# Pre-norm block with masked dense layer, attention and clustered feed-forward passes

A Trainium2 kernel in raw Bass, and a series of changes to it. Each change is traced through the code, then its result is given.

`schedule()` emits one list of steps, and each engine's stream walks that list in order and issues its own part of every step. Most matrix products run on TensorE as three float32r products of a high and a low part; transposes rotate over four PSUM banks `t_bank` and products over four banks `m_bank`. ScalarE evacuates banks and normalises rows, VectorE forms low parts, statistics and residual sums, Pool finishes `rstd` and does masking and bias work, and the sync stream loads inputs and stores results. Counting semaphores order the streams: `t_done`, `t_hi` and `t_free` for transposes, `m_done`, `m_act` and `m_dve` for products, with wait values computed from positions in the list. `y_tok` doubles as staging space for raw weights, biases and Gelu results before its tiles receive the feed-forward outputs.

## The inputs

The reference program's inputs, by name, type and shape:

~~~text
L0_attn_a_x: float32 [4, 512, 512]
L0_attn_a_w1: float32 [512, 512]
L0_attn_a_w2: float32 [512, 512]
L0_attn_a_b2: float32 [512]
L0_attn_a_sparse_mask: float32 [512, 512]
L0_attn_b_Wqkv: float32 [512, 384]
L0_attn_b_bqkv: float32 [384]
L0_attn_b_Wo: float32 [128, 512]
L0_attn_b_bo: float32 [512]
L0_ffn_weight: float32 [512, 512]
L0_ffn_bias: float32 [512]
L0_ffn_centroids: float32 [64, 512]
L0_ffn_assignments: int32 [512]
~~~

## The kernel

This version passes the check below.

~~~python
from contextlib import ExitStack
import concourse.bass as bass
from concourse import mybir
F32 = mybir.dt.float32
F32R = mybir.dt.float32r
I32 = mybir.dt.int32
ALU = mybir.AluOpType
ACT = mybir.ActivationFunctionType
AX = mybir.AxisListType
P = 128
NB, S, D = 4, 512, 512
TPB = S // P
NT = NB * TPB
KC = D // P
DH = D // 4
NC = 64
EPS = 1e-5
THRESHOLD = 0.01
INV_TEMPERATURE = 10.0
SCALE = float(DH) ** -0.5
T_BANKS = 4
M_BANKS = 4
FREED_BY_VECTOR = ("attn", "q", "k", "pv", "wo")
def schedule():
    o = []
    def step(*s):
        o.append(s)
    def transposed(what, b, t):
        step("T", what, b, t)
        step("lo", what, b, t)
    def residual(what, stage, b, t):
        step(what, "", b, t)
        step("stats", stage, b, t)
    for c in range(KC):
        step("T", "w2", 0, c)
        step("w1", "", 0, c)
        step("lo", "w2", 0, c)
    for t in range(TPB):
        step("M", "attn", 0, t)
        step("mask_attn", "", 0, t)
        if t:
            step("split_attn", "", 0, t - 1)
            step("norm", 1, 0, t - 1)
        step("stats", 1, 0, t)
    step("T", "x1", 0, 0)
    step("split_attn", "", 0, TPB - 1)
    step("norm", 1, 0, TPB - 1)
    step("lo", "x1", 0, 0)
    for t in range(1, TPB):
        transposed("x1", 0, t)
    step("onehot", "", 0, 0)
    for t in range(TPB):
        step("T", "ffn", 0, t)
        if t >= 2:
            step("T", "x1", 1, t - 2)
        step("M", "y1", 0, t)
        if t:
            residual("x1", 2, 0, t - 1)
        step("lo", "ffn", 0, t)
        if t >= 2:
            step("lo", "x1", 1, t - 2)
        step("stats", 1, 1, t)
        if t:
            step("norm", 1, 1, t - 1)
            if t >= 2:
                step("norm", 2, 0, t - 2)
    transposed("cen", 0, 0)
    for b in range(1, NB):
        for t in range(TPB):
            jobs = []
            if b == 1 and t < 2:
                jobs.append(("x1", 1, t + 2))
            if b == 1 or t + 1 < TPB:
                jobs.append(("x2", b - 1, t + (b > 1)))
            for job in jobs:
                step("T", *job)
            step("M", "y1", b, t)
            if t:
                residual("x1", 2, b, t - 1)
            elif b == 1:
                residual("x1", 2, 0, TPB - 1)
            for job in jobs:
                step("lo", *job)
            if b == 1 and t == 0:
                step("norm", 1, 1, TPB - 1)
                step("norm", 2, 0, TPB - 2)
            elif b == 1 and t == 1:
                step("norm", 2, 0, TPB - 1)
            elif t >= 2:
                step("norm", 2, b, t - 2)
            if b + 1 < NB:
                step("stats", 1, b + 1, t)
                if t:
                    step("norm", 1, b + 1, t - 1)
        step("M", "cl2", b - 1, 0)
        residual("x1", 2, b, TPB - 1)
        step("norm", 2, b, TPB - 2)
        if b + 1 < NB:
            step("norm", 1, b + 1, TPB - 1)
            for t in range(TPB):
                step("T", "x1", b + 1, t)
                if t == TPB - 1:
                    step("T", "x2", b, 0)
                step("M", "dn2", b - 1, t)
                if t == 0:
                    step("norm", 2, b, TPB - 1)
                step("lo", "x1", b + 1, t)
                if t == TPB - 1:
                    step("lo", "x2", b, 0)
                if t == 0:
                    step("T", "tc2", b - 1, 0)
                    step("logit2", "", b - 1, 0)
                if t == 2:
                    step("prob2", "", b - 1, 0)
    clustered(step, transposed, 2)
    for t in range(TPB):
        step("masked", "x2", 0, t)
    for t in range(TPB):
        residual("x2", 3, 0, t)
        if t:
            step("norm", 3, 0, t - 1)
            transposed("x3", 0, t - 1)
    step("norm", 3, 0, TPB - 1)
    transposed("x3", 0, TPB - 1)
    for b in range(NB):
        step("M", "q", b, 0)
        if b:
            residual("x3", 4, b - 1, TPB - 1)
            step("norm", 4, b - 1, TPB - 2)
            transposed("x4", b - 1, 0)
        step("M", "k", b, 0)
        step("lo_q", "", b, 0)
        if b:
            step("norm", 4, b - 1, TPB - 1)
            transposed("x4", b - 1, 1)
        step("M", "v", b, 0)
        step("lo_k", "", b, 0)
        if b + 1 < NB:
            for t in range(TPB):
                step("bias_o", "", b, t)
                step("masked", "x2", b + 1, t)
        else:
            for t in range(TPB):
                step("bias_o", "", b, t)
        if b:
            transposed("x4", b - 1, 2)
            transposed("x4", b - 1, 3)
        for t in range(TPB):
            step("M", "sc", b, t)
            step("exp", "", b, t)
            if t == 1:
                transposed("v", b, 0)
        if b:
            step("M", "cl4", b - 1, 0)
        if b + 1 < NB:
            residual("x2", 3, b + 1, 0)
        for t in range(TPB):
            step("T", "p", b, t)
            if b + 1 < NB and t >= 2:
                step("T", "x3", b + 1, t - 2)
            if b and (b < NB - 1 or t < 1) and t < TPB - 1:
                step("M", "dn4", b - 1, t)
            step("lo", "p", b, t)
            if b + 1 < NB:
                if t >= 2:
                    step("lo", "x3", b + 1, t - 2)
                step("norm", 3, b + 1, t)
                if t + 1 < TPB:
                    residual("x2", 3, b + 1, t + 1)
            if b and t == 0:
                step("T", "tc4", b - 1, 0)
            if b and t == 0:
                step("logit4", "", b - 1, 0)
            if b and t == 2:
                step("prob4", "", b - 1, 0)
        step("M", "pv", b, 0)
        if b + 1 < NB:
            step("T", "x3", b + 1, TPB - 2)
            if b:
                step("M", "dn4", b - 1, TPB - 1)
            step("lo", "x3", b + 1, TPB - 2)
        step("lo_o", "", b, 0)
        if b + 1 < NB:
            step("T", "x3", b + 1, TPB - 1)
        for t in range(TPB):
            step("M", "wo", b, t)
        if b + 1 < NB:
            step("lo", "x3", b + 1, TPB - 1)
        for t in range(TPB - 1):
            residual("x3", 4, b, t)
            if t:
                step("norm", 4, b, t - 1)
    step("M", "dn4", NB - 2, 1)
    residual("x3", 4, NB - 1, TPB - 1)
    step("norm", 4, NB - 1, TPB - 2)
    clustered(step, transposed, 4)
    outs = [divmod(n if n < NT - 2 * TPB else n + TPB if n < NT - TPB else n - TPB, TPB) for n in range(NT)]
    for out in outs:
        step("masked", "out", *out)
        step("out", "", *out)
    return o
def clustered(step, transposed, stage):
    b, what = NB - 1, f"x{stage}"
    dense, clusters = f"dn{stage}", f"cl{stage}"
    for t in range(TPB):
        if t < 2 and stage == 2:
            step("M", dense, b - 1, t)
        if t == 0:
            step("norm", stage, b, TPB - 1)
        transposed(what, b, t)
        if stage == 2 and t == 0:
            step("T", "tc2", b - 1, 0)
            step("logit2", "", b - 1, 0)
        if stage == 2 and t == 1:
            step("prob2", "", b - 1, 0)
    step("M", clusters, b, 0)
    step("M", dense, b, 0)
    step("T", f"tc{stage}", b, 0)
    step(f"logit{stage}", "", b, 0)
    step("M", dense, b, 1)
    step(f"prob{stage}", "", b, 0)
    step("M", dense, b, 2)
    step(f"best{stage}", "", 0, 0)
    step("M", dense, b, 3)
    step(f"mask{stage}", "", 0, 0)
    step("M", dense, b - 1, 2)
    step("M", dense, b - 1, 3)
def masked_by_vector(kind, b, t):
    return b * TPB + t < TPB and t % 2 == 0 if kind == "x2" else t % TPB == 2
def program(nc, x_d, w1_d, w2_d, b2_d, sparse_d, wqkv_d, bqkv_d, wo_d, bo_d, ffn_d, fb_d, cen_d,
            assign_d, out_d):
    STEPS = schedule()
    T_AT = {}
    M_AT = {}
    for s in STEPS:
        if s[0] == "T":
            T_AT[s[1:]] = len(T_AT)
        if s[0] in ("best2", "best4"):
            T_AT[s[0], 0, 0] = len(T_AT)
        if s[0] in ("mask2", "mask4"):
            M_AT[s[0], 0, 0] = len(M_AT)
        if s[0] == "M":
            M_AT[s[1:]] = len(M_AT)
    M_JOBS = list(M_AT)
    STAT_AT = {s[1:]: n for n, s in enumerate([s for s in STEPS if s[0] == "stats"])}
    MASK_AT = {s[1:]: n for n, s in enumerate([s for s in STEPS if s[0] == "masked" and not masked_by_vector(*s[1:])])}
    BIAS_AT = {s[2:]: n for n, s in enumerate([s for s in STEPS if s[0] == "bias_o"])}
    NORM_AT = {s[1:]: n for n, s in enumerate([s for s in STEPS if s[0] == "norm"])}
    HI_JOBS = [j for j in T_AT if j[0] not in ("tc2", "tc4", "best2", "best4")]
    HI_AT = {j: n for n, j in enumerate(HI_JOBS)}
    SOFT = [(s[0][-1], s[2]) for s in STEPS if s[0] in ("logit2", "logit4")]
    assert list(T_AT.values()) == [T_AT[j] for j in [
        (s[1:] if s[0] == "lo" else ("tc" + s[0][-1], s[2], 0) if s[0] in ("logit2", "logit4") else (s[0], 0, 0))
        for s in STEPS if s[0] in ("lo", "logit2", "logit4", "best2", "best4")]]
    ctx = ExitStack()
    with ctx:
        def sb(name, shape, dt=F32):
            return ctx.enter_context(nc.sbuf_tensor(name, shape, dt))
        def sem(name):
            return ctx.enter_context(nc.semaphore(name))
        x_tok = sb("x_tok", [P, NT, D])
        y_tok = sb("y_tok", [P, NT, D])
        odd_hi = sb("odd_hi", [P, KC, S], F32R)
        odd_lo = sb("odd_lo", [P, KC, S], F32R)
        even_hi = sb("even_hi", [P, KC, S], F32R)
        even_lo = sb("even_lo", [P, KC, S], F32R)
        xn_odd = sb("xn_odd", [P, TPB, D])
        xn_even = sb("xn_even", [P, TPB, D])
        w2_raw = sb("w2_raw", [P, KC, D])
        w1_raw = y_tok[:, KC:2 * KC, :]
        ffn_raw = w2_raw
        w1_hi, w1_lo = even_hi, even_lo
        w2t_hi = sb("w2t_hi", [P, KC, D], F32R)
        w2t_lo = sb("w2t_lo", [P, KC, D], F32R)
        pt_hi, pt_lo = w2t_hi, w2t_lo
        sparse = y_tok[:, NT - 2 * KC:NT - KC, :]
        attn_f = y_tok[:, NT - KC:NT, :]
        attn_hi = sb("attn_hi", [P, KC, D], F32R)
        attn_lo = sb("attn_lo", [P, KC, D], F32R)
        ffn_hi = sb("ffn_hi", [P, KC, D], F32R)
        ffn_lo = sb("ffn_lo", [P, KC, D], F32R)
        cen_hl = sb("cen_hl", [P, KC, 2 * NC], F32R)
        wqkv_raw = y_tok[:, 2 * KC:3 * KC, 0:3 * DH]
        wo_raw = y_tok[:, NT - 3, :]
        wqkv_hi = sb("wqkv_hi", [P, KC, 3 * DH], F32R)
        wqkv_lo = sb("wqkv_lo", [P, KC, 3 * DH], F32R)
        wo_hi = sb("wo_hi", [P, D], F32R)
        wo_lo = sb("wo_lo", [P, D], F32R)
        p_tok = w2_raw
        gelu = y_tok[:, NT - 2:NT, :]
        q_hi = attn_hi[:, 0, :]
        q_lo = attn_hi[:, 1, :]
        k_hi = attn_hi[:, 2, :]
        k_lo = attn_hi[:, 3, :]
        v_hi = attn_lo[:, 0, :]
        v_lo = attn_lo[:, 1, :]
        o_hi = attn_lo[:, 2, :]
        o_lo = attn_lo[:, 3, :]
        vt = sb("vt", [P, S])
        lg = sb("lg", [P, S])
        cen_raw = lg[0:NC, :]
        cl = sb("cl", [P, TPB, NC])
        ce = sb("ce", [P, TPB, NC])
        best = sb("best", [P, TPB, NC])
        best1 = sb("best1", [P, NC])
        onehot = sb("onehot", [P, D], F32R)
        assign = y_tok[:, 2, :].bitcast(I32)
        cluster = sb("cluster", [P, 1])
        csel = sb("csel", [P, P], F32R)
        csel1 = sb("csel1", [NC, 1])
        rows = sb("rows", [P, D])
        ident = sb("ident", [P, P])
        ones = sb("ones", [P, P], F32R)
        bias1 = sb("bias1", [P, D], F32R)
        bias2 = sb("bias2", [P, D], F32R)
        bias_raw = y_tok[0:33, 0:2, :]
        bqkv = sb("bqkv", [P, 3])
        bo = sb("bo", [P, D])
        half = sb("half", [P, 1])
        st = sb("st", [P, 2, 6])
        mv = sb("mv", [P, 4 * NT, 2])
        ve = sb("ve", [P, 4 * NT])
        rstd = sb("rstd", [P, 4 * NT])
        nbias = sb("nbias", [P, 4 * NT])
        mx = sb("mx", [P, NT])
        nmx = sb("nmx", [P, NT])
        den = sb("den", [P, NT])
        rden = sb("rden", [P, NT])
        cmx = sb("cmx", [P, TPB])
        csum = sb("csum", [P, TPB])
        crec = sb("crec", [P, TPB])
        qsel = sb("qsel", [P, 2, NT])
        t_bank = [ctx.enter_context(nc.psum_tensor(f"t_bank{i}", [P, 512], F32)) for i in range(T_BANKS)]
        m_bank = [ctx.enter_context(nc.psum_tensor(f"m_bank{i}", [P, 512], F32)) for i in range(M_BANKS)]
        ld = {k: sem("ld_" + k) for k in ("w2", "w1", "sparse", "x0", "x1", "x2", "x3", "ffn", "cen",
                                          "wqkv", "wo", "small", "bias")}
        consts = sem("consts")
        t_done = sem("t_done")
        t_hi = sem("t_hi")
        t_free = sem("t_free")
        m_done = sem("m_done")
        m_act = sem("m_act")
        m_dve = sem("m_dve")
        m_hi = sem("m_hi")
        stats_done = sem("stats_done")
        rstd_done = sem("rstd_done")
        norm_done = sem("norm_done")
        w1_hi_done = sem("w1_hi_done")
        w1_split = sem("w1_split")
        attn_hi_done = sem("attn_hi_done")
        attn_split = sem("attn_split")
        bias_split = sem("bias_split")
        late_split = sem("late_split")
        x1_done = sem("x1_done")
        x2_done = sem("x2_done")
        out_done = sem("out_done")
        bo_added = sem("bo_added")
        y_masked = sem("y_masked")
        max_done = sem("max_done")
        c_shift = sem("c_shift")
        c_exp = sem("c_exp")
        csel_done = sem("csel_done")
        best_done = sem("best_done")
        onehot_done = sem("onehot_done")
        chain = sem("chain")
        pchain = sem("pchain")
        stored = sem("stored")
        def m_freed(m):
            dve = M_JOBS[m][0] in FREED_BY_VECTOR
            n = sum((j[0] in FREED_BY_VECTOR) == dve for j in M_JOBS[:m + 1])
            return (m_dve if dve else m_act), n
        def feat(tensor, t):
            return tensor[:, :, t * P:(t + 1) * P]
        def clustered_in(b):
            return (odd_hi, odd_lo) if b == NB - 1 else (even_hi, even_lo)
        def f32(ap):
            return ap.bitcast(F32)
        def split_of(what, b, t):
            if what in ("x1", "x3"):
                return feat(odd_hi, t), feat(odd_lo, t)
            if what in ("x2", "x4"):
                hi, lo = clustered_in(b)
                return feat(hi, t), feat(lo, t)
            if what == "w2":
                return w2t_hi[:, t, :], w2t_lo[:, t, :]
            if what == "ffn":
                return ffn_hi[:, t, :], ffn_lo[:, t, :]
            if what == "cen":
                return cen_hl[:, :, 0:NC], cen_hl[:, :, NC:2 * NC]
            if what == "v":
                return v_hi, v_lo
            return feat(pt_hi, t), feat(pt_lo, t)
        def bank_view(what, bank):
            if what == "cen":
                return bank[:, 0:KC * NC].rearrange("p (k c) -> p k c", k=KC)
            if what in ("w2", "ffn", "v"):
                return bank[:, :]
            return bank[:, :].rearrange("p (k c) -> p k c", k=KC)
        block = ctx.enter_context(nc.Block())
        @block.sync
        def _(sp):
            rows_of = lambda d: d.rearrange("(c p) n -> p c n", p=P)
            def load_x(b):
                sp.dma_start(x_tok[:, b * TPB:(b + 1) * TPB, :], rows_of(x_d[b])).then_inc(ld[f"x{b}"], 16)
            sp.dma_start(w2_raw[:, :, :], rows_of(w2_d)).then_inc(ld["w2"], 16)
            sp.dma_start(w1_raw[:, :, :], rows_of(w1_d)).then_inc(ld["w1"], 16)
            load_x(0)
            sp.dma_start(sparse, rows_of(sparse_d)).then_inc(ld["sparse"], 16)
            sp.dma_start(cen_raw, cen_d).then_inc(ld["cen"], 16)
            sp.wait_ge(t_done, T_AT["w2", 0, KC - 1] + 1)
            sp.dma_start(ffn_raw[:, :, :], rows_of(ffn_d)).then_inc(ld["ffn"], 16)
            load_x(1)
            sp.wait_ge(attn_split, KC)
            sp.dma_start(wo_raw, wo_d).then_inc(ld["wo"], 16)
            sp.dma_start(wqkv_raw, rows_of(wqkv_d)).then_inc(ld["wqkv"], 16)
            load_x(2)
            load_x(3)
            outs = [b * TPB + t for kind, _, b, t in STEPS if kind == "out"]
            for at, n in enumerate(outs):
                sp.wait_ge(out_done, at + 1)
                sp.dma_start(out_d[n // TPB, (n % TPB) * P:(n % TPB + 1) * P, :], x_tok[:, n, :]).then_inc(stored, 16)
            sp.wait_ge(stored, 16 * NT)
        @block.gpsimd
        def _(pool):
            pchained = [0]
            def link(ins):
                pchained[0] += 1
                ins.then_inc(pchain, 1)
                pool.wait_ge(pchain, pchained[0])
            pool.memset(ident[:, :], 0.0).then_inc(pchain, 1)
            pchained[0] += 1
            pool.wait_ge(pchain, 1)
            pool.affine_select(out=ident[:, :], in_=ident[:, :], compare_op=ALU.not_equal, fill=1.0,
                               base=0, pattern=[[-1, P]], channel_multiplier=1).then_inc(consts, 1)
            pool.memset(half[:, :], -0.5).then_inc(consts, 1)
            pool.memset(f32(ones[:, :]), 1.0).then_inc(consts, 1)
            pool.memset(f32(bias1[:, :]), 0.0).then_inc(consts, 1)
            pool.memset(f32(bias2[:, :]), 0.0).then_inc(consts, 1)
            pool.memset(f32(csel[:, :]), 0.0).then_inc(consts, 1)
            pool.memset(best[:, :, :], 0.0).then_inc(consts, 1)
            pool.iota(cluster[:, :], pattern=[[0, 1]], base=0, channel_multiplier=1,
                      allow_small_or_imprecise_dtypes=True).then_inc(consts, 1)
            pool.wait_ge(ld["small"], 96)
            pool.wait_ge(consts, 8)
            for j, bias in enumerate((bias1, bias2)):
                link(pool.tensor_copy(bias[32:33, :], bias_raw[32:33, j, :]))
                link(pool.tensor_copy(bias[0:1, :], bias_raw[0:1, j, :]))
                pool.tensor_tensor(bias[32:33, :], bias_raw[32:33, j, :], f32(bias[32:33, :]),
                                   ALU.subtract).then_inc(bias_split, 1)
                pool.wait_ge(bias_split, j + 1)
            pieces = [("hi", c) for c in range(KC + 1)] + [("lo", c) for c in range(KC + 1)]
            def split_late(part, c):
                if (part, c) == ("hi", 0):
                    pool.wait_ge(ld["wqkv"], 16)
                    pool.wait_ge(ld["wo"], 16)
                if (part, c) == ("lo", 0):
                    pool.wait_ge(late_split, KC + 1)
                raw = wo_raw if c == KC else wqkv_raw[:, c, :]
                hi = wo_hi[:, :] if c == KC else wqkv_hi[:, c, :]
                lo = wo_lo[:, :] if c == KC else wqkv_lo[:, c, :]
                if part == "hi":
                    pool.tensor_copy(hi, raw).then_inc(late_split, 1)
                else:
                    pool.tensor_tensor(lo, raw, f32(hi), ALU.subtract).then_inc(late_split, 1)
            for kind, what, b, t in STEPS:
                n = b * TPB + t
                if kind == "stats":
                    at = STAT_AT[what, b, t]
                    i = (what - 1) * NT + n
                    pool.wait_ge(stats_done, at + 1)
                    link(pool.tensor_scalar(ve[:, i:i + 1], mv[:, i, 1:2], EPS, None, ALU.add))
                    link(pool.tensor_tensor(rstd[:, i:i + 1], ve[:, i:i + 1], half[:, :], ALU.pow))
                    pool.tensor_scalar(nbias[:, i:i + 1], mv[:, i, 0:1], rstd[:, i:i + 1], -1.0, ALU.mult,
                                       ALU.mult).then_inc(rstd_done, 1)
                    if (what == 2 and b >= 1 or what == 1 and b >= 2) and pieces:
                        split_late(*pieces.pop(0))
                elif kind == "masked" and (what, b, t) in MASK_AT:
                    last = "mask2" if what == "x2" else "mask4"
                    pool.wait_ge(*m_freed(M_AT[last, 0, 0]))
                    pool.wait_ge(*m_freed(M_AT["dn2" if what == "x2" else "dn4", b, t]))
                    pool.tensor_tensor(y_tok[:, n, :], y_tok[:, n, :], rows[:, :], ALU.mult).then_inc(y_masked, 1)
                elif kind == "bias_o":
                    pool.wait_ge(norm_done, NORM_AT[3, b, t] + 1)
                    if n == 0:
                        pool.wait_ge(ld["bias"], 16)
                    pool.tensor_tensor(x_tok[:, n, :], x_tok[:, n, :], bo[:, :], ALU.add).then_inc(bo_added, 1)
        @block.scalar
        def _(act):
            act.dma_start(bias_raw[0:1, 0, :], b2_d.rearrange("(a n) -> a n", a=1)).then_inc(ld["small"], 16)
            act.dma_start(bias_raw[32:33, 0, :], b2_d.rearrange("(a n) -> a n", a=1)).then_inc(ld["small"], 16)
            act.dma_start(bias_raw[0:1, 1, :], fb_d.rearrange("(a n) -> a n", a=1)).then_inc(ld["small"], 16)
            act.dma_start(bias_raw[32:33, 1, :], fb_d.rearrange("(a n) -> a n", a=1)).then_inc(ld["small"], 16)
            act.dma_start(bqkv[:, :], bqkv_d.rearrange("(j p) -> p j", p=P),
                          allow_slow_non_contiguous=True).then_inc(ld["small"], 16)
            act.dma_start(assign, assign_d.rearrange("(a n) -> a n", a=1).broadcast_to([P, D])).then_inc(ld["small"], 16)
            act.dma_start(bo[:, :], bo_d.rearrange("(a n) -> a n", a=1).broadcast_to([P, D])).then_inc(ld["bias"], 16)
            for kind, what, b, t in STEPS:
                n = b * TPB + t
                if kind == "w1":
                    if t == 0:
                        act.wait_ge(ld["w1"], 16)
                    act.activation(w1_hi[:, t, :], w1_raw[:, t, :], ACT.Copy).then_inc(w1_hi_done, 1)
                elif kind == "norm":
                    i = (what - 1) * NT + n
                    dst = (xn_odd, xn_even)[(what - 1) % 2]
                    act.wait_ge(rstd_done, STAT_AT[what, b, t] + 1)
                    if b:
                        act.wait_ge(t_done, T_AT[f"x{what}", b - 1, t] + 1)
                    elif what >= 3:
                        act.wait_ge(t_done, T_AT[f"x{what - 2}", NB - 1, t] + 1)
                    act.activation(dst[:, t, :], x_tok[:, n, :], ACT.Identity, bias=nbias[:, i:i + 1],
                                   scale=rstd[:, i:i + 1]).then_inc(norm_done, 1)
                elif kind == "T" and (what, b, t) in HI_AT:
                    j = T_AT[what, b, t]
                    act.wait_ge(t_done, j + 1)
                    if what == "x1" and b >= 1:
                        act.wait_ge(m_done, M_AT["y1", b - 1, t] + 1)
                    elif what == "x2" and b == NB - 1:
                        act.wait_ge(m_done, M_AT["y1", b, t] + 1)
                    elif what == "x2":
                        act.wait_ge(m_done, (M_AT["dn2", b - 1, t] if b else M_AT["attn", 0, KC - 1]) + 1)
                    elif what == "x3":
                        act.wait_ge(m_done, (M_AT["v", b - 1, 0] if b else M_AT["dn2", NB - 1, t]) + 1)
                    elif what == "x4" and b == NB - 1:
                        act.wait_ge(m_done, M_AT["v", b, 0] + 1)
                    elif what == "x4":
                        act.wait_ge(m_done, (M_AT["dn4", b - 1, t] if b else M_AT["dn2", NB - 2, t]) + 1)
                    elif what in ("p", "v") and b >= 1:
                        act.wait_ge(m_done, M_AT["pv", b - 1, 0] + 1)
                    elif what in ("p", "v"):
                        act.wait_ge(m_done, M_AT["y1", NB - 1, TPB - 1] + 1)
                    act.activation(split_of(what, b, t)[0], bank_view(what, t_bank[j % T_BANKS]), ACT.Copy).then_inc(t_hi, 1)
                elif kind == "split_attn":
                    act.wait_ge(*m_freed(M_AT["attn", 0, t]))
                    act.activation(attn_hi[:, t, :], attn_f[:, t, :], ACT.Copy).then_inc(attn_hi_done, 1)
                elif kind == "M" and what != "attn" and what != "wo":
                    m = M_AT[what, b, t]
                    bank = m_bank[m % M_BANKS]
                    if what != "sc":
                        act.wait_ge(m_done, m + 1)
                    if what == "y1":
                        if n >= 2:
                            act.wait_ge(x1_done, n - 1)
                        act.activation(gelu[:, n % 2, :], bank[:, :], ACT.Gelu).then_inc(m_act, 1)
                    elif what in ("dn2", "dn4"):
                        if what == "dn4":
                            act.wait_ge(x2_done, n + 1)
                        elif n == 2 * KC:
                            act.wait_ge(late_split, 2 * KC + 2)
                        elif n == NT - 2:
                            act.wait_ge(x1_done, NT)
                        act.activation(y_tok[:, n, :], bank[:, :], ACT.Copy).then_inc(m_act, 1)
                    elif what in ("cl2", "cl4"):
                        first = "tc2" if b or what == "cl2" else "tc2"
                        if what == "cl2" and b:
                            act.wait_ge(t_done, T_AT["tc2", b - 1, 0] + 1)
                        if what == "cl4":
                            act.wait_ge(t_done, (T_AT["tc4", b - 1, 0] if b else T_AT["tc2", NB - 1, 0]) + 1)
                        act.activation(lg[:, :], bank[:, :], ACT.Copy).then_inc(m_act, 1)
                    elif what in ("q", "k"):
                        if b:
                            act.wait_ge(m_done, M_AT["sc", b - 1, TPB - 1] + 1)
                        j = "qk".index(what)
                        if b == 0 and what == "q":
                            act.wait_ge(ld["small"], 96)
                        act.activation((q_hi, k_hi)[j], bank[:, :], ACT.Identity,
                                       bias=bqkv[:, j:j + 1]).then_inc(m_hi, 1)
                    elif what == "v":
                        if b:
                            act.wait_ge(t_done, T_AT["v", b - 1, 0] + 1)
                        else:
                            act.wait_ge(late_split, 2 * KC + 2)
                        act.activation(vt[:, :], bank[:, :], ACT.Identity, bias=bqkv[:, 2:3]).then_inc(m_act, 1)
                    elif what == "pv":
                        if b:
                            act.wait_ge(m_done, M_AT["wo", b - 1, TPB - 1] + 1)
                        act.activation(o_hi, bank[:, :], ACT.Copy).then_inc(m_hi, 1)
                elif kind == "exp":
                    m = M_AT["sc", b, t]
                    act.wait_ge(max_done, n + 1)
                    if b:
                        act.wait_ge(t_done, T_AT["p", b - 1, t] + 1)
                    act.activation(p_tok[:, t, :], m_bank[m % M_BANKS][:, :], ACT.Exp, bias=nmx[:, n:n + 1],
                                   scale=SCALE, accum_out=den[:, n:n + 1]).then_inc(m_act, 1)
                elif kind in ("logit2", "logit4"):
                    act.wait_ge(c_shift, SOFT.index((kind[-1], b)) + 1)
                    act.activation(ce[:, :, :], cl[:, :, :], ACT.Exp, scale=INV_TEMPERATURE).then_inc(c_exp, 1)
                elif kind in ("mask2", "mask4"):
                    m = M_AT[kind, 0, 0]
                    act.wait_ge(m_done, m + 1)
                    if kind == "mask4":
                        act.wait_ge(y_masked, sum(s[0] == "x2" for s in MASK_AT))
                        act.wait_ge(x2_done, NT)
                    act.activation(rows[:, :], m_bank[m % M_BANKS][:, :], ACT.Copy).then_inc(m_act, 1)
        @block.vector
        def _(dve):
            chained = [0]
            def link(ins):
                chained[0] += 1
                ins.then_inc(chain, 1)
                dve.wait_ge(chain, chained[0])
            for kind, what, b, t in STEPS:
                n = b * TPB + t
                if kind == "lo":
                    j = T_AT[what, b, t]
                    hi, lo = split_of(what, b, t)
                    dve.wait_ge(t_hi, HI_AT[what, b, t] + 1)
                    dve.tensor_tensor(lo, bank_view(what, t_bank[j % T_BANKS]), f32(hi), ALU.subtract).then_inc(t_free, 1)
                elif kind == "stats":
                    i = (what - 1) * NT + n
                    at = STAT_AT[what, b, t]
                    if what == 1:
                        dve.wait_ge(ld[f"x{b}"], 16)
                    elif what == 4:
                        dve.wait_ge(*m_freed(M_AT["wo", b, t]))
                    else:
                        dve.wait_ge((x1_done, x2_done)[what - 2], n + 1)
                    link(dve.bn_stats(st[:, at % 2, :], x_tok[:, n, :]))
                    dve.bn_aggr(mv[:, i, :], st[:, at % 2, :]).then_inc(stats_done, 1)
                elif kind == "w1":
                    dve.wait_ge(w1_hi_done, t + 1)
                    dve.tensor_tensor(w1_lo[:, t, :], w1_raw[:, t, :], f32(w1_hi[:, t, :]),
                                      ALU.subtract).then_inc(w1_split, 1)
                elif kind == "mask_attn":
                    m = M_AT["attn", 0, t]
                    if t == 0:
                        dve.wait_ge(ld["sparse"], 16)
                    dve.wait_ge(m_done, m + 1)
                    dve.tensor_tensor(attn_f[:, t, :], m_bank[m % M_BANKS][:, :], sparse[:, t, :],
                                      ALU.mult).then_inc(m_dve, 1)
                elif kind == "split_attn":
                    dve.wait_ge(attn_hi_done, t + 1)
                    dve.tensor_tensor(attn_lo[:, t, :], attn_f[:, t, :], f32(attn_hi[:, t, :]),
                                      ALU.subtract).then_inc(attn_split, 1)
                elif kind == "onehot":
                    dve.wait_ge(consts, 8)
                    dve.wait_ge(ld["small"], 96)
                    dve.tensor_scalar(onehot[:, :], assign, cluster[:, 0:1], None, ALU.is_equal)\
                       .then_inc(onehot_done, 1)
                elif kind == "x1":
                    dve.wait_ge(*m_freed(M_AT["y1", b, t]))
                    dve.tensor_tensor(x_tok[:, n, :], x_tok[:, n, :], gelu[:, n % 2, :], ALU.add).then_inc(x1_done, 1)
                elif kind in ("x2", "out"):
                    late = kind == "out"
                    if masked_by_vector(kind, b, t):
                        dve.wait_ge(*m_freed(M_AT["mask4" if late else "mask2", 0, 0]))
                        dve.wait_ge(*m_freed(M_AT["dn4" if late else "dn2", b, t]))
                        link(dve.tensor_tensor(y_tok[:, n, :], y_tok[:, n, :], rows[:, :], ALU.mult))
                    else:
                        dve.wait_ge(y_masked, MASK_AT[kind, b, t] + 1)
                    dve.scalar_tensor_tensor(out=x_tok[:, n, :], in0=y_tok[:, n, :], scalar=qsel[:, int(late), n:n + 1],
                                             in1=x_tok[:, n, :], op0=ALU.mult, op1=ALU.add)\
                       .then_inc(out_done if late else x2_done, 1)
                elif kind in ("lo_q", "lo_k"):
                    c = ("lo_q", "lo_k").index(kind)
                    m = M_AT["qk"[c], b, 0]
                    hi, lo = ((q_hi, q_lo), (k_hi, k_lo))[c]
                    dve.wait_ge(m_hi, 3 * b + c + 1)
                    dve.scalar_tensor_tensor(out=lo, in0=m_bank[m % M_BANKS][:, :], scalar=bqkv[:, c:c + 1],
                                             in1=f32(hi), op0=ALU.add, op1=ALU.subtract).then_inc(m_dve, 1)
                elif kind == "lo_o":
                    m = M_AT["pv", b, 0]
                    dve.wait_ge(m_hi, 3 * b + 3)
                    dve.tensor_tensor(o_lo, m_bank[m % M_BANKS][:, :], f32(o_hi), ALU.subtract).then_inc(m_dve, 1)
                elif kind == "exp":
                    m = M_AT["sc", b, t]
                    dve.wait_ge(m_done, m + 1)
                    link(dve.tensor_reduce(out=mx[:, n:n + 1], in_=m_bank[m % M_BANKS][:, :], op=ALU.max, axis=AX.X))
                    dve.tensor_scalar(nmx[:, n:n + 1], mx[:, n:n + 1], -SCALE, None, ALU.mult).then_inc(max_done, 1)
                elif kind == "x3":
                    m = M_AT["wo", b, t]
                    dve.wait_ge(*m_freed(M_AT["sc", b, t]))
                    link(dve.reciprocal(rden[:, n:n + 1], den[:, n:n + 1]))
                    dve.wait_ge(m_done, m + 1)
                    dve.wait_ge(bo_added, BIAS_AT[b, t] + 1)
                    dve.scalar_tensor_tensor(out=x_tok[:, n, :], in0=m_bank[m % M_BANKS][:, :],
                                             scalar=rden[:, n:n + 1], in1=x_tok[:, n, :],
                                             op0=ALU.mult, op1=ALU.add).then_inc(m_dve, 1)
                elif kind in ("logit2", "logit4"):
                    tc = T_AT["tc" + kind[-1], b, 0]
                    at = SOFT.index((kind[-1], b))
                    bank = t_bank[tc % T_BANKS][:, :].rearrange("p (t h c) -> p t c h", t=TPB, h=2)
                    dve.wait_ge(t_done, tc + 1)
                    if at:
                        dve.wait_ge(c_exp, at)
                    dve.tensor_reduce(out=cl[:, :, :], in_=bank, op=ALU.add, axis=AX.X).then_inc(t_free, 1)
                    dve.wait_ge(t_free, tc + 1)
                    link(dve.tensor_reduce(out=cmx[:, :], in_=cl[:, :, :], op=ALU.max, axis=AX.X))
                    dve.tensor_tensor(cl[:, :, :], cl[:, :, :], cmx[:, :].unsqueeze(2).broadcast_to([P, TPB, NC]),
                                      ALU.subtract).then_inc(c_shift, 1)
                elif kind in ("prob2", "prob4"):
                    at = SOFT.index((kind[-1], b))
                    late = kind == "prob4"
                    dve.wait_ge(c_exp, at + 1)
                    link(dve.tensor_reduce(out=csum[:, :], in_=ce[:, :, :], op=ALU.add, axis=AX.X))
                    link(dve.reciprocal(crec[:, :], csum[:, :]))
                    link(dve.tensor_tensor(cl[:, :, :], ce[:, :, :], crec[:, :].unsqueeze(2).broadcast_to([P, TPB, NC]),
                                           ALU.mult))
                    link(dve.tensor_reduce(out=cmx[:, :], in_=cl[:, :, :], op=ALU.max, axis=AX.X))
                    dve.tensor_scalar(qsel[:, int(late), b * TPB:(b + 1) * TPB], cmx[:, :], THRESHOLD, None, ALU.is_gt)
                    if late and b == 0:
                        link(dve.tensor_copy(best[:, :, :], cl[:, :, :]))
                    else:
                        link(dve.tensor_tensor(best[:, :, :], best[:, :, :], cl[:, :, :], ALU.max))
                elif kind in ("best2", "best4"):
                    tm = T_AT[kind, 0, 0]
                    dve.tensor_reduce(out=best1[:, :], in_=best[:, :, :].rearrange("p t c -> p c t"), op=ALU.max,
                                      axis=AX.X).then_inc(best_done, 1)
                    dve.wait_ge(t_done, tm + 1)
                    dve.tensor_reduce(out=csel1[:, :], in_=t_bank[tm % T_BANKS][0:NC, 0:P], op=ALU.max,
                                      axis=AX.X).then_inc(t_free, 1)
                    dve.wait_ge(t_free, tm + 1)
                    dve.tensor_scalar(csel[0:NC, :], csel1[:, :].broadcast_to([NC, P]), THRESHOLD, None,
                                      ALU.is_gt).then_inc(csel_done, 1)
        @block.tensor
        def _(pe):
            pe.wait_ge(consts, 8)
            def products(bank, pairs, bias=None, first=True, last=True):
                count = 3 * len(pairs) + (bias is not None)
                n = 0
                for (a_hi, a_lo), (w_hi, w_lo) in pairs:
                    for a, w in ((a_hi, w_hi), (a_lo, w_hi), (a_hi, w_lo)):
                        ins = pe.matmul(bank[:, :], a, w, start=(first and n == 0), stop=(last and n == count - 1))
                        n += 1
                if bias is not None:
                    ins = pe.matmul(bank[:, :], ones[:, :], bias[:, :], start=False, stop=True)
                return ins
            def t_free_for(j):
                if j >= T_BANKS:
                    pe.wait_ge(t_free, j - T_BANKS + 1)
                return t_bank[j % T_BANKS]
            def m_free_for(m):
                if m >= M_BANKS:
                    pe.wait_ge(*m_freed(m - M_BANKS))
                return m_bank[m % M_BANKS]
            def split_ready(what, b, t):
                pe.wait_ge(t_free, T_AT[what, b, t] + 1)
            for kind, what, b, t in STEPS:
                n = b * TPB + t
                if kind == "T":
                    j = T_AT[what, b, t]
                    bank = t_free_for(j)
                    if what in ("x1", "x2", "x3", "x4"):
                        stage = int(what[1])
                        src = (xn_odd, xn_even)[(stage - 1) % 2][:, t, :]
                        pe.wait_ge(norm_done, NORM_AT[stage, b, t] + 1)
                        blocks = [src[:, c * P:(c + 1) * P] for c in range(KC)]
                    elif what in ("w2", "ffn"):
                        raw = w2_raw if what == "w2" else ffn_raw
                        if t == 0:
                            pe.wait_ge(ld[what], 16)
                        blocks = [raw[:, c, t * P:(t + 1) * P] for c in range(KC)]
                    elif what == "cen":
                        pe.wait_ge(ld["cen"], 16)
                        blocks = [cen_raw[:, c * P:(c + 1) * P] for c in range(KC)]
                    elif what == "v":
                        pe.wait_ge(*m_freed(M_AT["v", b, 0]))
                        blocks = [vt[:, c * P:(c + 1) * P] for c in range(KC)]
                    elif what == "p":
                        pe.wait_ge(*m_freed(M_AT["sc", b, t]))
                        blocks = [p_tok[:, t, c * P:(c + 1) * P] for c in range(KC)]
                    else:
                        pe.wait_ge(*m_freed(M_AT["cl" + what[-1], b, 0]))
                        blocks = [lg[:, c * P:(c + 1) * P] for c in range(TPB)]
                    for c, blk in enumerate(blocks):
                        r = blk.shape[0]
                        ins = pe.transpose(bank[:, c * r:(c + 1) * r], blk, ident[0:r, 0:r])
                    ins.then_inc(t_done, 1)
                elif kind == "M":
                    m = M_AT[what, b, t]
                    bank = m_free_for(m)
                    cols = slice(t * P, (t + 1) * P)
                    if what == "attn":
                        for c in range(KC):
                            if t == 0:
                                pe.wait_ge(w1_split, c + 1)
                                split_ready("w2", 0, c)
                            ins = products(bank, [((w1_hi[:, c, cols], w1_lo[:, c, cols]),
                                                   (w2t_hi[:, c, :], w2t_lo[:, c, :]))], first=c == 0, last=c == KC - 1)
                    elif what == "y1":
                        if b == 0 and t == 0:
                            pe.wait_ge(attn_split, KC)
                            pe.wait_ge(bias_split, 2)
                        split_ready("x1", b, t)
                        ins = products(bank, [((odd_hi[:, c, cols], odd_lo[:, c, cols]),
                                               (attn_hi[:, c, :], attn_lo[:, c, :])) for c in range(KC)], bias1)
                    elif what in ("cl2", "cl4"):
                        if what == "cl2" and b == 0:
                            split_ready("cen", 0, 0)
                        split_ready("x" + what[-1], b, TPB - 1)
                        for c in range(KC):
                            for h, a in enumerate(clustered_in(b)):
                                ins = pe.matmul(bank[:, :], cen_hl[:, c, :], a[:, c, :],
                                                start=(c + h == 0), stop=(c == KC - 1 and h == 1))
                    elif what in ("dn2", "dn4"):
                        if what == "dn2" and n == 0:
                            split_ready("ffn", 0, KC - 1)
                        hi, lo = clustered_in(b)
                        ins = products(bank, [((hi[:, c, cols], lo[:, c, cols]),
                                               (ffn_hi[:, c, :], ffn_lo[:, c, :])) for c in range(KC)], bias2)
                    elif what in ("q", "k", "v"):
                        w = slice("qkv".index(what) * DH, ("qkv".index(what) + 1) * DH)
                        if b == 0 and what == "q":
                            pe.wait_ge(late_split, 2 * KC + 2)
                        if what == "q":
                            split_ready("x3", b, TPB - 1)
                        ins = products(bank, [((wqkv_hi[:, c, w], wqkv_lo[:, c, w]),
                                               (odd_hi[:, c, :], odd_lo[:, c, :])) for c in range(KC)])
                    elif what == "sc":
                        if t == 0:
                            pe.wait_ge(*m_freed(M_AT["k", b, 0]))
                        ins = products(bank, [((q_hi[:, cols], q_lo[:, cols]), (k_hi, k_lo))])
                    elif what == "pv":
                        split_ready("v", b, 0)
                        split_ready("p", b, TPB - 1)
                        ins = products(bank, [((v_hi[:, c * P:(c + 1) * P], v_lo[:, c * P:(c + 1) * P]),
                                               (pt_hi[:, c, :], pt_lo[:, c, :])) for c in range(KC)])
                    elif what == "wo":
                        if t == 0:
                            pe.wait_ge(*m_freed(M_AT["pv", b, 0]))
                        ins = products(bank, [((o_hi[:, cols], o_lo[:, cols]), (wo_hi[:, :], wo_lo[:, :]))])
                    ins.then_inc(m_done, 1)
                elif kind in ("best2", "best4"):
                    j = T_AT[kind, 0, 0]
                    bank = t_free_for(j)
                    pe.wait_ge(best_done, 1 + (kind == "best4"))
                    pe.transpose(bank[0:NC, 0:P], best1[:, :], ident[:, :]).then_inc(t_done, 1)
                elif kind in ("mask2", "mask4"):
                    m = M_AT[kind, 0, 0]
                    bank = m_free_for(m)
                    pe.wait_ge(csel_done, 1 + (kind == "mask4"))
                    pe.wait_ge(onehot_done, 1)
                    pe.matmul(bank[:, :], csel[:, :], onehot[:, :], start=True, stop=True).then_inc(m_done, 1)
_INS = ["L0_attn_a_x", "L0_attn_a_w1", "L0_attn_a_w2", "L0_attn_a_b2", "L0_attn_a_sparse_mask", "L0_attn_b_Wqkv",
        "L0_attn_b_bqkv", "L0_attn_b_Wo", "L0_attn_b_bo", "L0_ffn_weight", "L0_ffn_bias", "L0_ffn_centroids",
        "L0_ffn_assignments"]
def kernel(**inputs):
    import numpy as np
    import concourse.bacc as bacc
    from concourse.bass_utils import run_bass_kernel_spmd
    nc = bacc.Bacc("TRN2", target_bir_lowering=False, num_devices=1)
    arrays, args = {}, []
    for name in _INS:
        a = np.ascontiguousarray(inputs[name])
        arrays[f"in_{name}"] = a
        args.append(nc.dram_tensor(f"in_{name}", a.shape, mybir.dt.from_np(a.dtype), kind="ExternalInput").ap())
    out = nc.dram_tensor("out", (NB, S, D), F32, kind="ExternalOutput").ap()
    program(nc, *args, out)
    r = run_bass_kernel_spmd(nc, [arrays], core_ids=[0])
    return r.results[0]["out"]
~~~

## The check

Each version is built for the chip and then run in the instruction-level simulator with its race detector on. The run must end, and the outputs must be finite and agree with the reference within bounds. A version can fail by a data race (a PSUM bank conflict among them), a semaphore race, a deadlock, NaN or inf, wrong values, a read of memory that it has not written, or a refusal by the build. The simulator fills memory that was never written with NaN and refuses most reads of bytes that still belong to an earlier tile.

## Change 1, to the kernel above

~~~diff
--- before.py
+++ after.py
@@ -780,7 +780,7 @@
                     elif what == "y1":
                         if b == 0 and t == 0:
                             pe.wait_ge(attn_split, KC)
-                            pe.wait_ge(bias_split, 2)
+                            pe.wait_ge(bias_split, 4)
                         split_ready("x1", b, t)
                         ins = products(bank, [((odd_hi[:, c, cols], odd_lo[:, c, cols]),
                                                (attn_hi[:, c, :], attn_lo[:, c, :])) for c in range(KC)], bias1)
~~~

The change raises the count of `bias_split` that the TensorE stream waits for before the first `y1` product from 2 to 4. Two things are to be checked: whether the Pool stream's increments of `bias_split` bring it to the count now waited for, and whether `bias1` and `bias2` are both complete when the first product that reads each of them is issued.

`bias_split` is raised by Pool's `ALU.subtract).then_inc(bias_split, 1)` inside `for j, bias in enumerate((bias1, bias2))`. The loop makes two trips with one increment each, so the count ends at 2. TensorE now asks for 4 in `pe.wait_ge(bias_split, 4)`.

The subtract of trip 0 is the last write of `bias1`, and that of trip 1 the last write of `bias2`. Both tensors are complete at count 2, so the data is ready and only the count is out of reach.

The four `attn` products have brought `m_done` to 4. TensorE stops before `y1` (0, 0), product 4, so the fifth increment is never issued. ScalarE waits for `m_done` 5 before its Gelu, and `m_act` stays 0. VectorE gets through `lo` of `ffn` tile 0 and the fifth `stats`, then stops at `x1` (0, 0), which needs `m_act` 1. Pool, five `stats` served, waits for `stats_done` 6 from VectorE. Sync waits for `out_done` 1. Every stream is stopped behind TensorE, and the run cannot end.

Verdict: it deadlocks.

Result: the version deadlocked.

~~~text
DeadlockException: Deadlock detected!
simulate(): machine quiescent with 32 timeline(s) still parked — deadlock:
  core 0 I-1438: parked on SemWait { wait: SyncWait { sync_type: semaphore, id: 118, ant_name: Some("m_act"), wait_mode: sem_ge_imm, wait_value: Some(1), wait_reg: None }, receive_overhead_ns: 7 }
  core 0 I-1440: parked on DeviceAcquire { device: Engine { engine: DVE, component: WAIT_STAGE }, role: OTHER, parts: DeviceParts { mask: 65535, mode: 0 } }
  core 0 I-1442: parked on DeviceAcquire { device: Engine { engine: DVE, component: WAIT_STAGE }, role: OTHER, parts: DeviceParts { mask: 65535, mode: 0 } }
  core 0 I-1444: parked on DeviceAcquire { device: Engine { engine: DVE, component: WAIT_STAGE }, role: OTHER, parts: DeviceParts { mask: 65535, mode: 0 } }
[cut]
~~~

## Change 2, to the kernel above

This one passes the check and is taken as given; some later changes start from it.

~~~diff
--- before.py
+++ after.py
@@ -474,6 +474,16 @@
                                        ALU.mult).then_inc(rstd_done, 1)
                     if (what == 2 and b >= 1 or what == 1 and b >= 2) and pieces:
                         split_late(*pieces.pop(0))
+                elif kind == "biases":
+                    pool.wait_ge(ld["small"], 96)
+                    pool.wait_ge(consts, 8)
+                    pool.wait_ge(rstd_done, TPB)
+                    for j, bias in enumerate((bias1, bias2)):
+                        link(pool.tensor_copy(bias[32:33, :], bias_raw[32:33, j, :]))
+                        link(pool.tensor_copy(bias[0:1, :], bias_raw[0:1, j, :]))
+                        pool.tensor_tensor(bias[32:33, :], bias_raw[32:33, j, :], f32(bias[32:33, :]),
+                                           ALU.subtract).then_inc(bias_split, 1)
+                        pool.wait_ge(bias_split, j + 1)
                 elif kind == "masked" and (what, b, t) in MASK_AT:
                     last = "mask2" if what == "x2" else "mask4"
                     pool.wait_ge(*m_freed(M_AT[last, 0, 0]))
~~~

## Change 3, on top of change 2

~~~diff
--- before.py
+++ after.py
@@ -42,6 +42,7 @@
             step("split_attn", "", 0, t - 1)
             step("norm", 1, 0, t - 1)
         step("stats", 1, 0, t)
+    step("biases", "", 0, 0)
     step("T", "x1", 0, 0)
     step("split_attn", "", 0, TPB - 1)
     step("norm", 1, 0, TPB - 1)
@@ -171,8 +172,6 @@
                 step("T", "tc4", b - 1, 0)
             if b and t == 0:
                 step("logit4", "", b - 1, 0)
-            if b and t == 2:
-                step("prob4", "", b - 1, 0)
         step("M", "pv", b, 0)
         if b + 1 < NB:
             step("T", "x3", b + 1, TPB - 2)
@@ -182,6 +181,8 @@
         step("lo_o", "", b, 0)
         if b + 1 < NB:
             step("T", "x3", b + 1, TPB - 1)
+        if b:
+            step("prob4", "", b - 1, 0)
         for t in range(TPB):
             step("M", "wo", b, t)
         if b + 1 < NB:
@@ -211,18 +212,18 @@
         if stage == 2 and t == 0:
             step("T", "tc2", b - 1, 0)
             step("logit2", "", b - 1, 0)
-        if stage == 2 and t == 1:
-            step("prob2", "", b - 1, 0)
+    if stage == 2:
+        step("prob2", "", b - 1, 0)
     step("M", clusters, b, 0)
+    step("T", f"tc{stage}", b, 0)
     step("M", dense, b, 0)
-    step("T", f"tc{stage}", b, 0)
     step(f"logit{stage}", "", b, 0)
     step("M", dense, b, 1)
     step(f"prob{stage}", "", b, 0)
+    step(f"best{stage}", "", 0, 0)
     step("M", dense, b, 2)
-    step(f"best{stage}", "", 0, 0)
+    step(f"mask{stage}", "", 0, 0)
     step("M", dense, b, 3)
-    step(f"mask{stage}", "", 0, 0)
     step("M", dense, b - 1, 2)
     step("M", dense, b - 1, 3)
 def masked_by_vector(kind, b, t):
@@ -440,14 +441,6 @@
             pool.memset(best[:, :, :], 0.0).then_inc(consts, 1)
             pool.iota(cluster[:, :], pattern=[[0, 1]], base=0, channel_multiplier=1,
                       allow_small_or_imprecise_dtypes=True).then_inc(consts, 1)
-            pool.wait_ge(ld["small"], 96)
-            pool.wait_ge(consts, 8)
-            for j, bias in enumerate((bias1, bias2)):
-                link(pool.tensor_copy(bias[32:33, :], bias_raw[32:33, j, :]))
-                link(pool.tensor_copy(bias[0:1, :], bias_raw[0:1, j, :]))
-                pool.tensor_tensor(bias[32:33, :], bias_raw[32:33, j, :], f32(bias[32:33, :]),
-                                   ALU.subtract).then_inc(bias_split, 1)
-                pool.wait_ge(bias_split, j + 1)
             pieces = [("hi", c) for c in range(KC + 1)] + [("lo", c) for c in range(KC + 1)]
             def split_late(part, c):
                 if (part, c) == ("hi", 0):
@@ -733,6 +726,7 @@
                         ins = pe.matmul(bank[:, :], a, w, start=(first and n == 0), stop=(last and n == count - 1))
                         n += 1
                 if bias is not None:
+                    pe.wait_ge(bias_split, 2)
                     ins = pe.matmul(bank[:, :], ones[:, :], bias[:, :], start=False, stop=True)
                 return ins
             def t_free_for(j):
@@ -790,7 +784,6 @@
                     elif what == "y1":
                         if b == 0 and t == 0:
                             pe.wait_ge(attn_split, KC)
-                            pe.wait_ge(bias_split, 2)
                         split_ready("x1", b, t)
                         ins = products(bank, [((odd_hi[:, c, cols], odd_lo[:, c, cols]),
                                                (attn_hi[:, c, :], attn_lo[:, c, :])) for c in range(KC)], bias1)
~~~

The change moves the bias split into a scheduled `biases` step, moves its wait into `products`, and reorders `prob2`, `prob4`, `tc`, `best` and `mask` steps. Two things are to be checked: whether `bias_raw` is read and `bias_split` reaches 2 before anything overwrites `y_tok` there or reads `bias1` and `bias2`, and whether `cl`, `ce` and the banks are reused only after their last readers.

Pool reaches `biases` after four `stats` steps. Those read `half` before the branch's `consts` wait, but `stats_done` follows VectorE's first `lo`, which follows ScalarE's `t_hi`, which follows a transpose issued after `pe.wait_ge(consts, 8)`. `pool.wait_ge(rstd_done, TPB)` completes the fourth `nbias` before the one-row copies, and two subtracts bring `bias_split` to 2. `products` waits for that 2 before each bias matmul. `bias_raw` is `y_tok` tiles 0 and 1, which ScalarE rewrites after `m_done` of `dn2` (0, 0) and (0, 1), hence after those waits. The first place holds.

`prob4` of batch b-1 now follows `lo_o` of batch b, while the next `logit4` lies in the following iteration or in `clustered`. `prob2` of batch 2 precedes `logit2` of batch 3. VectorE therefore finishes with `cl` and `ce` before raising the `c_shift` that lets ScalarE refill `ce`.

`tc` still precedes `best` among the transposes, as `logit` precedes `best` among the releases. `tc` needs ScalarE's `lg` copy and a bank released earlier, `best` needs `prob`, and `mask` needs `csel`; none needs a `dn` product placed after it. `M_AT` numbers banks from the new order.

Verdict: it passes the check.

Result: the version passed the check.

## Change 4, to the kernel above

~~~diff
--- before.py
+++ after.py
@@ -715,12 +715,12 @@
         @block.tensor
         def _(pe):
             pe.wait_ge(consts, 8)
-            def products(bank, pairs, bias=None, first=True, last=True):
+            def products(bank, pairs, bias=None):
                 count = 3 * len(pairs) + (bias is not None)
                 n = 0
                 for (a_hi, a_lo), (w_hi, w_lo) in pairs:
                     for a, w in ((a_hi, w_hi), (a_lo, w_hi), (a_hi, w_lo)):
-                        ins = pe.matmul(bank[:, :], a, w, start=(first and n == 0), stop=(last and n == count - 1))
+                        ins = pe.matmul(bank[:, :], a, w, start=(n == 0), stop=(n == count - 1))
                         n += 1
                 if bias is not None:
                     ins = pe.matmul(bank[:, :], ones[:, :], bias[:, :], start=False, stop=True)
@@ -771,16 +771,15 @@
                     bank = m_free_for(m)
                     cols = slice(t * P, (t + 1) * P)
                     if what == "attn":
-                        for c in range(KC):
-                            if t == 0:
-                                pe.wait_ge(w1_split, c + 1)
-                                split_ready("w2", 0, c)
-                            ins = products(bank, [((w1_hi[:, c, cols], w1_lo[:, c, cols]),
-                                                   (w2t_hi[:, c, :], w2t_lo[:, c, :]))], first=c == 0, last=c == KC - 1)
+                        if t == 0:
+                            pe.wait_ge(w1_split, KC)
+                            split_ready("w2", 0, KC - 1)
+                        ins = products(bank, [((w1_hi[:, c, cols], w1_lo[:, c, cols]),
+                                               (w2t_hi[:, c, :], w2t_lo[:, c, :])) for c in range(KC)])
                     elif what == "y1":
                         if b == 0 and t == 0:
                             pe.wait_ge(attn_split, KC)
-                            pe.wait_ge(bias_split, 2)
+                            pe.wait_ge(bias_split, 1)
                         split_ready("x1", b, t)
                         ins = products(bank, [((odd_hi[:, c, cols], odd_lo[:, c, cols]),
                                                (attn_hi[:, c, :], attn_lo[:, c, :])) for c in range(KC)], bias1)
@@ -829,7 +828,6 @@
                     m = M_AT[kind, 0, 0]
                     bank = m_free_for(m)
                     pe.wait_ge(csel_done, 1 + (kind == "mask4"))
-                    pe.wait_ge(onehot_done, 1)
                     pe.matmul(bank[:, :], csel[:, :], onehot[:, :], start=True, stop=True).then_inc(m_done, 1)
 _INS = ["L0_attn_a_x", "L0_attn_a_w1", "L0_attn_a_w2", "L0_attn_a_b2", "L0_attn_a_sparse_mask", "L0_attn_b_Wqkv",
         "L0_attn_b_bqkv", "L0_attn_b_Wo", "L0_attn_b_bo", "L0_ffn_weight", "L0_ffn_bias", "L0_ffn_centroids",
~~~

The change gathers the `attn` waits ahead of one `products` call, lowers the `bias_split` wait to 1 and drops the `onehot_done` wait. Two things are to be checked: whether `bias2` is ordered before the first `dn2` product by the waits that remain, and whether `csel_done` orders the write of `onehot` before the matmul that reads it.

Pool's opening loop ends its trip for `bias2` with `pool.wait_ge(bias_split, j + 1)`, a wait for 2, and only then enters the step loop that raises `rstd_done`. ScalarE's first `norm` waits for `rstd_done` 1, and TensorE's `T` of `x1` (0, 0) waits for `norm_done` 1. So `bias2` is complete before even the first `y1` product, and the first `dn2` comes later in the same stream. The wait at 1 loses nothing.

For `attn`, `w1_split` at `KC` and `t_free` at 4 cover all four chunks. VectorE raises both in the first four `w1` and `lo` steps, ahead of its first `mask_attn`. One call makes 12 matmuls, with `start` on 0 and `stop` on 11.

VectorE writes `onehot` at its own step and `csel` at `best2`, far down the same queue. The Trainium skill's PSUM page calls that queue strict FIFO, and `link` waits between the two steps make VectorE wait on completions of its later instructions. `csel_done`, raised by the `csel` write, therefore follows the `onehot` write, and the `mask2` matmul reads finished data.

Verdict: it passes the check.

Result: the version passed the check.

## Change 5, on top of change 3

~~~diff
--- before.py
+++ after.py
@@ -116,13 +116,21 @@
     clustered(step, transposed, 2)
     for t in range(TPB):
         step("masked", "x2", 0, t)
-    for t in range(TPB):
-        residual("x2", 3, 0, t)
         if t:
-            step("norm", 3, 0, t - 1)
-            transposed("x3", 0, t - 1)
+            residual("x2", 3, 0, t - 1)
+        if t >= 2:
+            step("norm", 3, 0, t - 2)
+            step("T", "x3", 0, t - 2)
+        if t >= 3:
+            step("lo", "x3", 0, t - 3)
+    residual("x2", 3, 0, TPB - 1)
+    step("norm", 3, 0, TPB - 2)
+    step("T", "x3", 0, TPB - 2)
     step("norm", 3, 0, TPB - 1)
-    transposed("x3", 0, TPB - 1)
+    step("lo", "x3", 0, TPB - 3)
+    step("T", "x3", 0, TPB - 1)
+    step("lo", "x3", 0, TPB - 2)
+    step("lo", "x3", 0, TPB - 1)
     for b in range(NB):
         step("M", "q", b, 0)
         if b:
~~~

The change interleaves the `masked`, residual, `norm`, `T` and `lo` steps for `x3` of batch 0, so that transposes run ahead of their `lo` steps. Two things are to be checked: whether the waits of all engines can still be met in the new order, with `T_AT` matching the order of `t_free` increments, and whether `y_masked`, `x2_done` and `stats_done` still count the tiles their waiters assume.

VectorE now runs `x2` and `stats` for tiles 0, 1 and 2, then `lo` 0, then `x2` and `stats` 3, then `lo` 1, 2 and 3. ScalarE alternates `norm` t with the high part of tile t, for t from 0 to 3. TensorE issues `T` 0 to 3. `lo` 0 needs `norm` 0, whose `stats` came earlier on VectorE, and `lo` 1 and `lo` 2 likewise. `norm` 3 needs the `stats` that follow `lo` 0, and of these four tiles `lo` 0 needs only tile 0. No wait points forward.

Transposes and `lo` steps both run 0, 1, 2, 3, so `T_AT` matches the `t_free` order. `T` 3 takes the bank four jobs back, that of `best2`, which VectorE released before this stretch. Four transposes outstanding fit four banks.

Pool masks tile 1, serves `stats` 0 and 1, masks tile 3, then serves `stats` 2 and 3. `MASK_AT` gives tiles 1 and 3 the indices 0 and 1, so VectorE waits for `y_masked` 1 and then 2. `x2_done` and `stats_done` still rise in tile order 0 to 3, which is the order `STAT_AT` numbers.

Verdict: it passes the check.

Result: the version passed the check.

## Change 6, to the kernel above

~~~diff
--- before.py
+++ after.py
@@ -42,6 +42,7 @@
             step("split_attn", "", 0, t - 1)
             step("norm", 1, 0, t - 1)
         step("stats", 1, 0, t)
+    step("biases", "", 0, 0)
     step("T", "x1", 0, 0)
     step("split_attn", "", 0, TPB - 1)
     step("norm", 1, 0, TPB - 1)
@@ -115,13 +116,21 @@
     clustered(step, transposed, 2)
     for t in range(TPB):
         step("masked", "x2", 0, t)
-    for t in range(TPB):
-        residual("x2", 3, 0, t)
         if t:
-            step("norm", 3, 0, t - 1)
-            transposed("x3", 0, t - 1)
+            residual("x2", 3, 0, t - 1)
+        if t >= 2:
+            step("norm", 3, 0, t - 2)
+            step("T", "x3", 0, t - 2)
+        if t >= 3:
+            step("lo", "x3", 0, t - 3)
+    residual("x2", 3, 0, TPB - 1)
+    step("norm", 3, 0, TPB - 2)
+    step("T", "x3", 0, TPB - 2)
     step("norm", 3, 0, TPB - 1)
-    transposed("x3", 0, TPB - 1)
+    step("lo", "x3", 0, TPB - 3)
+    step("T", "x3", 0, TPB - 1)
+    step("lo", "x3", 0, TPB - 2)
+    step("lo", "x3", 0, TPB - 1)
     for b in range(NB):
         step("M", "q", b, 0)
         if b:
@@ -171,8 +180,6 @@
                 step("T", "tc4", b - 1, 0)
             if b and t == 0:
                 step("logit4", "", b - 1, 0)
-            if b and t == 2:
-                step("prob4", "", b - 1, 0)
         step("M", "pv", b, 0)
         if b + 1 < NB:
             step("T", "x3", b + 1, TPB - 2)
@@ -182,6 +189,8 @@
         step("lo_o", "", b, 0)
         if b + 1 < NB:
             step("T", "x3", b + 1, TPB - 1)
+        if b:
+            step("prob4", "", b - 1, 0)
         for t in range(TPB):
             step("M", "wo", b, t)
         if b + 1 < NB:
@@ -211,18 +220,18 @@
         if stage == 2 and t == 0:
             step("T", "tc2", b - 1, 0)
             step("logit2", "", b - 1, 0)
-        if stage == 2 and t == 1:
-            step("prob2", "", b - 1, 0)
+    if stage == 2:
+        step("prob2", "", b - 1, 0)
     step("M", clusters, b, 0)
+    step("T", f"tc{stage}", b, 0)
     step("M", dense, b, 0)
-    step("T", f"tc{stage}", b, 0)
     step(f"logit{stage}", "", b, 0)
     step("M", dense, b, 1)
     step(f"prob{stage}", "", b, 0)
+    step(f"best{stage}", "", 0, 0)
     step("M", dense, b, 2)
-    step(f"best{stage}", "", 0, 0)
+    step(f"mask{stage}", "", 0, 0)
     step("M", dense, b, 3)
-    step(f"mask{stage}", "", 0, 0)
     step("M", dense, b - 1, 2)
     step("M", dense, b - 1, 3)
 def masked_by_vector(kind, b, t):
@@ -723,6 +732,7 @@
                         ins = pe.matmul(bank[:, :], a, w, start=(first and n == 0), stop=(last and n == count - 1))
                         n += 1
                 if bias is not None:
+                    pe.wait_ge(bias_split, 2)
                     ins = pe.matmul(bank[:, :], ones[:, :], bias[:, :], start=False, stop=True)
                 return ins
             def t_free_for(j):
@@ -780,7 +790,6 @@
                     elif what == "y1":
                         if b == 0 and t == 0:
                             pe.wait_ge(attn_split, KC)
-                            pe.wait_ge(bias_split, 2)
                         split_ready("x1", b, t)
                         ins = products(bank, [((odd_hi[:, c, cols], odd_lo[:, c, cols]),
                                                (attn_hi[:, c, :], attn_lo[:, c, :])) for c in range(KC)], bias1)
~~~

The change adds a `biases` step to the schedule, keeps the Pool stream's opening bias split, moves the `bias_split` wait into `products`, and reorders `x3`, `prob`, `tc`, `best` and `mask` steps. Two things are to be checked: whether `bias_split` reaches 2 with `bias1` and `bias2` final under the handlers present, and whether the reordered steps leave every wait satisfiable and every buffer free when rewritten.

In the Pool loop the chain tests `stats`, `masked` and `bias_o`; the scalar, vector and tensor chains also name their kinds and have no `else`, and sync takes `out`. The `biases` tuple falls through all of them. Pool's opening loop still splits both tensors, raises `bias_split` to 2 and waits for 2 before its step loop. Each bias matmul in `products` waits for 2, so `bias1` and `bias2` are final when read.

In the `x3` stretch VectorE takes `x2` and `stats` 0 to 2, `lo` 0, `x2` and `stats` 3, then `lo` 1 to 3. Every `lo` rests on `stats` already issued, transposes and releases both run 0 to 3, and `T` 3 reuses the bank `best2` gave back. ScalarE rewrites `odd_hi` tile t after `m_done` of `dn2` (3, t), its last reader.

`prob4` of batch b-1 precedes the next `logit4`, and `prob2` of batch 2 precedes `logit2` of batch 3, so `cl` and `ce` are consumed before refill. `tc` waits for the `lg` copy, `best` for `prob` and `mask` for `csel`, all placed ahead, and `M_AT` counts the moved `mask` in its new position.

Verdict: it passes the check.

Result: the version passed the check.

## Change 7, on top of change 2

~~~diff
--- before.py
+++ after.py
@@ -42,6 +42,7 @@
             step("split_attn", "", 0, t - 1)
             step("norm", 1, 0, t - 1)
         step("stats", 1, 0, t)
+    step("biases", "", 0, 0)
     step("T", "x1", 0, 0)
     step("split_attn", "", 0, TPB - 1)
     step("norm", 1, 0, TPB - 1)
@@ -171,8 +172,6 @@
                 step("T", "tc4", b - 1, 0)
             if b and t == 0:
                 step("logit4", "", b - 1, 0)
-            if b and t == 2:
-                step("prob4", "", b - 1, 0)
         step("M", "pv", b, 0)
         if b + 1 < NB:
             step("T", "x3", b + 1, TPB - 2)
@@ -219,10 +218,10 @@
     step(f"logit{stage}", "", b, 0)
     step("M", dense, b, 1)
     step(f"prob{stage}", "", b, 0)
+    step(f"best{stage}", "", 0, 0)
     step("M", dense, b, 2)
-    step(f"best{stage}", "", 0, 0)
+    step(f"mask{stage}", "", 0, 0)
     step("M", dense, b, 3)
-    step(f"mask{stage}", "", 0, 0)
     step("M", dense, b - 1, 2)
     step("M", dense, b - 1, 3)
 def masked_by_vector(kind, b, t):
@@ -733,6 +732,7 @@
                         ins = pe.matmul(bank[:, :], a, w, start=(first and n == 0), stop=(last and n == count - 1))
                         n += 1
                 if bias is not None:
+                    pe.wait_ge(bias_split, 2)
                     ins = pe.matmul(bank[:, :], ones[:, :], bias[:, :], start=False, stop=True)
                 return ins
             def t_free_for(j):
@@ -790,7 +790,6 @@
                     elif what == "y1":
                         if b == 0 and t == 0:
                             pe.wait_ge(attn_split, KC)
-                            pe.wait_ge(bias_split, 2)
                         split_ready("x1", b, t)
                         ins = products(bank, [((odd_hi[:, c, cols], odd_lo[:, c, cols]),
                                                (attn_hi[:, c, :], attn_lo[:, c, :])) for c in range(KC)], bias1)
~~~

The change adds a scheduled `biases` step, moves the `bias_split` wait into `products`, removes the `prob4` step from the batch loop and moves `best` and `mask` earlier. Two things are to be checked: whether `bias1` and `bias2` stay unwritten once `bias_split` has reached 2, and whether every part of `qsel` and `best` that later steps read has been written for every batch.

Pool's opening loop splits `bias1` and `bias2` and leaves `bias_split` at 2. The step list now also holds `biases`, and its branch repeats the split: a copy into `bias1` row 32, a copy into row 0, and a subtract back into row 32, which raises the count to 3.

The first `y1` product waits for `bias_split` at 2, a value the opening loop already reached. Its other tie to Pool runs through `norm_done` and `rstd_done`: `T` of `x1` tile 3 needs the fourth `nbias`, and the branch starts after that instruction. So nothing holds the bias matmul of `y1` (0, 0) until the second subtract on `bias1`. Between copy and subtract, row 32 holds the rounded bias instead of its remainder, and the ones product would add it nearly twice. The read of `bias1` races with that write.

A second fault is in `prob4`: it remains only for batch 3 in `clustered`, so `qsel[:, 1, 0:12]` is read by `out` unwritten, and `best` is never reset from stage 2. Those reads come at the kernel's end, long after `y1` (0, 0).

Verdict: it fails with a data race.

Result: the version failed with a data race.

~~~text
RaceCondition: Single-core race (core 0)
READ(bias1) without proper synchronization with prior op WRITE(bias1) which is Pool instruction #35, but this READ is only synchronized with Pool instructions through #32.
Prior Instruction I-157 :  PL TensorTensor wait:S[pchain]>=15 out=[dt.float32r@bias1_set+16384:[[512, 1], [1, 512]]] in=[dt.float32@y_tok_set+262144:[[8192, 1], [1, 512]], dt.float32@bias1_set+16384:[[512, 1], [1, 512]]] op=AluOpType.subtract  update:S[bias_split]++1
Current Instruction I-2401 :  PE Matmult wait:S[bias_split]>=2 out=[dt.float32@m_bank0_set:[[512, 128], [1, 512]]] in=[dt.float32r@bias1_set:[[512, 128], [1, 512]], dt.float32r@ones_set:[[128, 128], [1, 128]]] start_tensor_calc=False stop_tensor_calc=True tile_size=(128, 128) tile_position=(0, 0)  update:S[m_done]++1
~~~
